# A change to a kernel

A Trainium2 kernel in raw Bass. Each change is traced through the code before it is run; then its result is given, and at the end why.

## The inputs

From the reference program:

~~~python
kernel_name = 'mk_xattn_ffn_d1_seqx_r2_a4c3f5'
~~~

The reference program's inputs, by name, type and shape:

~~~text
x: float32 [16, 256, 512]
ctx_768: float32 [16, 256, 384]
L0_xattn_ln1_g: float32 [512]
L0_xattn_ln1_b: float32 [512]
L0_xattn_ln2_g: float32 [384]
L0_xattn_ln2_b: float32 [384]
L0_xattn_Wq: float32 [512, 512]
L0_xattn_bq: float32 [512]
L0_xattn_Wk: float32 [384, 512]
L0_xattn_bk: float32 [512]
L0_xattn_Wv: float32 [384, 512]
L0_xattn_bv: float32 [512]
L0_xattn_Wo: float32 [512, 512]
L0_xattn_bo: float32 [512]
L0_ffn_fast_b: float32 [16, 16]
L0_ffn_w_fc: float32 [2048, 512]
L0_ffn_w_proj: float32 [512, 2048]
L0_ffn_u: float32 [2048, 16]
L0_ffn_v: float32 [16, 512]
L0_ffn_gate: float32 []
~~~

## The kernel

This version passes the check below. Parts that the changes do not touch are left out, as marked.

~~~python
from contextlib import ExitStack
import concourse.bass as bass
from concourse import mybir
P = 128
ALU = mybir.AluOpType
# ... lines 6 to 11 stand in the diff
HI, LO = 0, 1
STEP = 2.0 ** -24
EPS = 1e-5
TILES = 4
TOK = TILES * P
NFF = 16
# ... lines 18 to 27 stand in the diff
def units_before(b, kept):
    if b < 0:
        return 0
    return b * sum(map(kept, BODY)) + sum(map(kept, FIRST))
def count(b, unit, kept=lambda u: True):
# ... lines 33 to 39 stand in the diff
    return count(b, unit, on_act)
# ... lines 41 to 47 stand in the diff
        return ("G0", "H0", "G1", "H1")[n % 4]
    return f"G{(n if n < 4 else n + 1) % 2}"
def bank_before(b, unit):
    seq, bank = unit_list(b), bank_of(b, unit)
    for u in reversed(seq[:seq.index(unit)]):
# ... lines 53 to 120 left out
    kind, _, n = word.partition(":")
# ... lines 122 to 128 left out
PROLOGUE = {
# ... lines 130 to 132 left out
        "ring:19 ring:20 ring:21 ring:22 ring:23 ring:24 ring:25 ring:26 ring:27 ring:28 ring:29 ring:30 ring:31 next "
    ).split(),
    "pe": (
# ... lines 136 to 142 stand in the diff
    "act": (
        "wqT:0 vecs wqT:2 abs:0 abs:1 wqT:3 g2 abs:2 tb Wo abs:4 abs:5 M:0 abs:6 M:1 nx0 wvT:0 store:0 store:1 nx1 "
        "wvT:1 abs:8 store:2 M:2 n1T:0 abs:9 n1T:1 nx2 store:3 store:4 abs:10 wvT:2 store:5 wvo:0 nx3 abs:12 n1T:2 "
        "nc0 abs:13 wvo:1 n1T:3 nc1 abs:14 store:6 abs:16 wvo:2 store:7 store:8 n2T:0 n2T:1 nc2 abs:17 abs:18 nc3 "
# ... lines 147 to 152 left out
    "dve": (
        "wqT:1 bqacc abs:3 bq:0 wkT:0 wkT:1 invert:0 wkT:2 xs01 xs23 abs:7 round:0 round:1 M:0 round:2 round:3 "
        "invert:1 M:1 round:4 round:5 round:6 coacc M:2 round:7 cs01 n1T:0 n1T:1 cs23 abs:11 abs:15 invert:2 round:8 "
# ... lines 156 to 167 stand in the diff
    steps = []
    for word in PROLOGUE[engine]:
        b = 0 if word.startswith("B.") else -1
        kind, _, n = word.removeprefix("B.").partition(":")
        if kind in JOB_KINDS:
# ... lines 173 to 177 left out
JOBS = [(word.partition(":")[0], int(word.partition(":")[2])) for word in PROLOGUE["pe"]
        if word.partition(":")[0] in JOB_KINDS]
def mk_xattn_ffn(nc, x, ctx_768, ln1_g, ln1_b, ln2_g, ln2_b, Wq, bq, Wk, bk, Wv, bv, Wo, bo,
                 fast_b, w_fc, w_proj, u, v, gate, out):
    NB, S, D = x.shape
    DC = ctx_768.shape[2]
    E = Wq.shape[1]
    HID = w_fc.shape[0]
    RK = fast_b.shape[0]
    KD, KC, KE = D // P, DC // P, E // P
    NG = NB * S // TOK
# ... lines 189 to 193 left out
    with ExitStack() as stack:
        def sb(name, shape, dt=F32, where=stack):
            return where.enter_context(nc.sbuf_tensor(name, shape, dt))
        def sem(name):
            return stack.enter_context(nc.semaphore(name))
        ident = sb("ident", [P, P])
        identh = sb("identh", [P, P], FP16)
        tbias = sb("tbias", [P, KC])
        scf = sb("scf", [P, NFF])
        inverse = sb("inverse_scales", [P, 2, 4])
        spc = sb("spc", [P, KD])
# ... lines 205 to 207 left out
        NV = 2 * KD + 2 * KC + KE
# ... lines 209 to 222 left out
        mhalf = sb("mhalf", [P, TILES])
# ... lines 224 to 234 left out
        projT = sb("projT", [P, NFF, D], F32R)
        M = sb("M", [P, 2, KD, DC], F32R)
# ... lines 237 to 242 left out
        FB = sb("FB", [P, KD, P], F32R)
# ... lines 244 to 270 left out
        ones = sb("ones", [P, P], F32, setup)
        bvrep = sb("bvrep", [P, KE, P], F32, setup)
        u_s = sb("u_s", [P, NFF, RK], F32, setup)
# ... lines 274 to 276 left out
        def under(name, shape, dt=F32):
            with ExitStack() as below_it:
                return sb(name, shape, dt, below_it)
        raw_of = [None, under("odd_halves", [P, 2, KD, TOK])]
        hi16_of = [None, under("odd_hi16", [P, KD, TOK], FP16)]
# ... lines 282 to 288 stand in the diff
        n1_rows = under("n1_rows", [P, TILES, D])
        pT = sb("pT", [P, 2, 2, 2, S], F32R)
        raw_of[0] = under("even_halves", [P, 2, KD, TOK])
        hi16_of[0] = under("even_hi16", [P, KD, TOK], FP16)
# ... lines 293 to 299 stand in the diff
        banks = {n: stack.enter_context(nc.psum_tensor(n, [P, 512], F32))
                 for n in ("G0", "G1", "H0", "H1", "O0", "O1", "O2", "O3")}
        g2_full, g2_made = sem("ln2_gains_in_PSUM"), sem("ln2_gains_made")
        rows_cleared = sem("rows_cleared")
        lowrank_in = sem("lowrank_in")
        vrows_in, vrows_turned, vcols_made = sem("vector_rows_in"), sem("vector_rows_turned"), sem("vector_columns_made")
# ... lines 306 to 311 stand in the diff
        x_in_s, ctx_in_s = sem("x_loaded"), sem("ctx_loaded")
        ring_in = [sem(f"ring{i}_in") for i in range(8)]
        stored = sem("stored")
# ... lines 315 to 318 left out
        job_act = sem("job_act")
        job_dve = sem("job_dve")
        own = sem("dve_chain")
        pool_own = sem("pool_chain")
        abs_done, abs_by_dve = sem("abs_sums_by_ScalarE"), sem("abs_sums_by_VectorE")
        scales_made, inverted = sem("scales_made"), sem("scales_inverted")
        tern_turned = sem("tern_turned")
        act_stored = sem("pieces_stored")
        u_scaled, uhi_made, unat_made = sem("u_scaled"), sem("u_hi_made"), sem("unat_made")
# ... lines 328 to 331 left out
        unit_full = sem("unit_full")
        unit_act = sem("unit_act")
        unit_dve = sem("unit_dve")
# ... lines 335 to 349 left out
        relu_made = sem("relu_made")
        square_made = sem("square_made")
        sqhi_made = sem("square_hi_made")
        sqlo_made = sem("square_lo_made")
        down_full = sem("down_full")
# ... lines 355 to 361 left out
        def job_count(n, engine):
            return sum(engine in job_engines(i) for i in range(n + 1))
        def job_read(e, n):
            last = job_engines(n)[-1]
            e.wait_ge(job_act if last == "act" else job_dve, job_count(n, last))
        def run_bodies(steps, engine):
# ... lines 368 to 370 left out
            for b in range(NG):
                steps(b, body_steps(b, engine))
        block = stack.enter_context(nc.Block())
        FBp = FB[:, :, :].rearrange("p k (a h n) -> p k a h n", a=2, h=2)
# ... lines 375 to 380 stand in the diff
        u4 = u_s[:, :, :].unsqueeze(2).broadcast_to([P, NFF, 4, RK])
        def block_of(blocks, rows, i, q):
            return (blocks[32 * q:32 * q + 32, i, :, :, :].rearrange("p t k n -> p (t k) n"),
                    rows[32 * i:32 * i + 32, :, :].rearrange("p t (k n) -> p (t k) n", n=P)[:, :, 32 * q:32 * q + 32])
        def piece_place(j):
# ... lines 386 to 388 left out
            return projT[:, 4 * q:4 * q + 4, t * P:(t + 1) * P]
        def piece_stored(e, j):
            e.wait_ge(act_stored, j + 1)
        def sums_by(engine, pieces):
# ... lines 393 to 400 stand in the diff
        def _(sp):
            def ring_load(k):
                src = (w_fc.rearrange("(k p) d -> k p d", p=P)[k] if k < NFF
                       else w_proj.rearrange("(t p) (c d) -> t p c d", p=P, d=D)[(k - NFF) // 4][:, k % 4, :])
# ... lines 405 to 409 left out
            def load_ctx(b):
                if b < 0:
                    sp.wait_ge(unit_full, n_full(b, ("n2T", 3)))
# ... lines 413 to 490 left out
        def _(pool):
# ... lines 492 to 503 left out
            def plink(ins):
                done["n"] += 1
                ins.then_inc(pool_own, 1)
                pool.wait_ge(pool_own, done["n"])
            def steps(b, todo, odd=None):
                g = b + 1
                par = 0 if b < 0 else (odd + 1) % 2 if odd is not None else (b + 1) % 2
                for st in todo:
# ... lines 512 to 541 left out
                    elif st[0] == "scale":
# ... lines 543 to 546 left out
                        if j < 4:
                            sc = scf[:, 4 * j:4 * j + 4]
                            nc.gpsimd.tensor_scalar(sc, asum[:, j, :], 1.0 / D, EPS, ALU.mult, ALU.max
                                                    ).then_inc(scales_made, 1)
                        else:
                            sc = spc[:, j - 4:j - 3]
                            plink(nc.gpsimd.tensor_tensor(psum4[:, 0:2], asum[:, j, 0:2], asum[:, j, 2:4], ALU.add))
# ... lines 554 to 559 stand in the diff
                            pool.wait_ge(job_dve, job_count(JOBS.index(("co", 0)), "dve"))
                            pool.wait_ge(tb_made, KC)
                        elif b == 0:
# ... lines 563 to 567 left out
                        for t in range(TILES) if st == "residual" else st[1:]:
                            nc.gpsimd.tensor_tensor(x2[par][:, t, :], xb[:, t, :], crow[:, :],
                                                    ALU.add).then_inc(res_made, 1)
            run_bodies(steps, "pool")
            for t in range(3):
                pool.wait_ge(y_made, 4 * (NG - 1) + t + 1)
                nc.gpsimd.tensor_tensor(x2[1][:, t, :], x2[1][:, t, :], ybuf[t], ALU.add).then_inc(y_added, 1)
        @block.scalar
        def _(act):
# ... lines 577 to 603 left out
            def unit(b, un):
# ... lines 605 to 622 left out
                elif kind == "n1T":
                    if b < 0 and t == 0:
                        job_read(act, JOBS.index(("wkT", KC - 1)))
                    nc.scalar.activation(group_of[0][:, HI, :, cols], wide, ACT.Copy).then_inc(unit_act, 1)
                elif kind == "n2T":
                    if b < 0 and t == 0:
                        act.wait_ge(tb_products, KC)
                    nc.scalar.activation(n2T[:, HI, :, cols], wide[:, 0:KC, :], ACT.Copy).then_inc(unit_act, 1)
                elif kind == "t":
                    if b < 0 and t == 0:
                        act.wait_ge(tb_made, KC)
                    nc.scalar.activation(tT[:, HI, t, :], bank[:, :], ACT.Identity, bias=tbias[:, t:t + 1]
                                         ).then_inc(unit_act, 1)
                elif kind == "w":
                    nc.scalar.activation(tT[:, HI, t, :], bank[:, :], ACT.Copy).then_inc(unit_act, 1)
                elif kind == "pT":
                    nc.scalar.activation(pT[:, HI, t, :, :], bank[:, :].rearrange("p (j q) -> p j q", j=2),
                                         ACT.Copy).then_inc(unit_act, 1)
# ... lines 641 to 663 stand in the diff
                        if g == 0 and t >= 2:
                            act.wait_ge(unit_full, n_full(b, ("n1T", t - 2)))
                        elif g > 0 and t == 0:
                            act.wait_ge(unit_full, n_full(g - 2, ("w", 2)))
                        if t == 0:
                            act.wait_ge(in_rstd_made, 2 * g + 1)
                        nc.scalar.activation(nrm[:, t % 2, :] if g == 0 else n1_rows[:, t, :], xb[:, t, :], ACT.Identity,
                                             scale=xrs[:, t:t + 1], bias=xnm[:, t:t + 1]).then_inc(n1_made, 1)
                    elif kind[:4] == "n1hi":
                        k = int(kind[4])
                        raw, halves = raw_of[(b + 1) % 2], group_of[(b + 1) % 2]
                        act.wait_ge(n1raw_made, KD * b + k + 1)
                        nc.scalar.activation(halves[:, HI, k, :], raw[:, LO, k, :], ACT.Copy).then_inc(n1hi_made, 1)
# ... lines 677 to 719 left out
                    elif kind == "vecs":
                        act.wait_ge(vrows_turned, 1)
                        nc.scalar.activation(vcols[:, :], banks["G1"][:, 0:NV], ACT.Copy).then_inc(vcols_made, 1)
                    elif kind == "g2":
                        act.wait_ge(g2_full, 1)
                        nc.scalar.activation(g2row, banks["G0"][:, 0:DC], ACT.Copy).then_inc(g2_made, 1)
                    elif kind == "uhi":
# ... lines 727 to 736 stand in the diff
                        nc.scalar.activation(sprow[:, :], banks["O0"][:, :], ACT.Copy).then_inc(sprow_made, 1)
                    elif kind == "store":
                        act.wait_ge(tern_turned, j + 1)
# ... lines 740 to 746 left out
        def _(dve):
            chain = {"n": 0}
            def link(ins):
                chain["n"] += 1
                ins.then_inc(own, 1)
                dve.wait_ge(own, chain["n"])
# ... lines 753 to 755 left out
            def job(n):
# ... lines 757 to 789 left out
                elif kind == "fb":
                    dve.wait_ge(job_act, job_count(n, "act"))
                    nc.vector.tensor_tensor(FBp[:, :, :, LO, :], fb_of(bank), FBp[:, :, :, HI, :], ALU.subtract
                                            ).then_inc(job_dve, 1)
            def unit(b, un):
# ... lines 795 to 798 left out
                if kind == "s":
                    dve.wait_ge(unit_full, n_full(b, un))
                    link(nc.vector.tensor_reduce(rowmax[:, t:t + 1], bank[:, 0:S], AX_X, ALU.max))
# ... lines 802 to 807 stand in the diff
                    here = x2[cur["par"]]
                    nc.vector.scalar_tensor_tensor(out=here[:, t, :], in0=bank[:, :], scalar=rinv[:, t:t + 1],
                                                   in1=here[:, t, :], op0=ALU.mult, op1=ALU.add
                                                   ).then_inc(unit_dve, 1)
                    dve.wait_ge(unit_dve, n_dve(b, un))
                    link_to_aggr(nc.vector.bn_stats(nst[:, t, :], here[:, t, :]))
                    link(nc.vector.bn_aggr(nmv[:, t, :], nst[:, t, :]))
                    nc.vector.tensor_scalar(nrs[:, t:t + 1], nmv[:, t, 1:2], EPS, None, ALU.add).then_inc(var_made, 1)
                    return
                dve.wait_ge(unit_act, n_act(b, un))
                if kind == "x":
                    nc.vector.tensor_tensor(group_of[0][:, LO, :, cols], wide, hi16_of[0][:, :, cols], ALU.subtract
                                            ).then_inc(unit_dve, 1)
# ... lines 821 to 841 left out
            def evacuate(g, t, cols=slice(0, D)):
                if g == NG - 1:
                    dve.wait_ge(down_full, NFF * g + NFF - 4 + t + 1)
                elif t == 0:
                    dve.wait_ge(down_full, NFF * (g + 1))
# ... lines 847 to 850 left out
            def steps(b, todo, odd=None):
                first = b < 0
                g = b + 1
# ... lines 854 to 860 stand in the diff
                        rows = group_of[(b + 1) % 2]
                        nc.vector.tensor_tensor(rows[:, LO, j, 0:DC], ctxb[:, j, :], rows[:, HI, j, 0:DC],
# ... lines 863 to 869 left out
                    elif kind[:4] == "n1lo":
                        k = int(kind[4])
                        raw, halves = raw_of[(b + 1) % 2], group_of[(b + 1) % 2]
# ... lines 873 to 892 left out
                    elif kind[:3] == "xlo":
                        k = int(kind[3])
                        raw, halves = raw_of[(b + 1) % 2], group_of[(b + 1) % 2]
# ... lines 896 to 925 left out
                    elif kind[:2] in ("xs", "cs"):
# ... lines 927 to 931 left out
                        for t in (0, 1) if part == "01" else (2, 3):
                            last = nc.vector.bn_stats(stats[:, t, :], src[:, t, :])
                        if part == "23":
                            link_to_aggr(last)
                            for t in range(TILES):
                                last = nc.vector.bn_aggr(means[:, t, :], stats[:, t, :])
                            link(last)
                            scale, shift = (1.0 + EPS, EPS * EPS) if what == "x" else (1.0, EPS)
# ... lines 940 to 942 left out
                    elif kind[:2] == "nX":
# ... lines 944 to 948 left out
                        nc.vector.tensor_scalar(rows, x2[cur["par"]][:, t, :], nmv[:, t, 0:1], nrs[:, t:t + 1],
                                                ALU.subtract, ALU.mult).then_inc(xn_made, 1)
# ... lines 951 to 958 left out
                    elif kind == "sq":
                        dve.wait_ge(relu_made, NFF * b + j + 1)
                        nc.vector.tensor_tensor(rbuf[:, j % 2, :], rbuf[:, j % 2, :], rbuf[:, j % 2, :], ALU.mult
# ... lines 962 to 968 stand in the diff
                        sc = scf[:, 4 * j:4 * j + 4] if j < 4 else spc[:, j - 4:j - 3]
                        nc.vector.reciprocal(inverse[:, j % 2, 0:4 if j < 4 else 1], sc).then_inc(inverted, 1)
                    elif kind == "round":
# ... lines 972 to 976 left out
                        nc.vector.tensor_scalar(rounded[:, j % 8, :], wring[:, gr % 2, i, :], inverse[:, gr % 2, row],
                                                STEP, ALU.mult, ALU.mult).then_inc(rounded_made, 1)
                    elif kind == "abs":
# ... lines 980 to 985 stand in the diff
                        link(nc.vector.reciprocal(urs[:, :], scf[:, :]))
                        link(nc.vector.tensor_scalar(urs[:, :], urs[:, :], gatec[:, 0:1], None, ALU.mult))
                        nc.vector.tensor_tensor(u_s[:, :, :], u_s[:, :, :],
                                                urs[:, :].unsqueeze(2).broadcast_to([P, NFF, RK]), ALU.mult
                                                ).then_inc(u_scaled, 1)
                    elif kind == "residual":
                        dve.wait_ge(x_in_s, 16)
                        dve.wait_ge(job_dve, job_count(JOBS.index(("co", 0)), "dve"))
                        dve.wait_ge(tb_made, KC)
                        nc.vector.tensor_tensor(x2[0][:, j, :], xb[:, j, :], crow[:, :], ALU.add).then_inc(res_made, 1)
# ... lines 996 to 1008 left out
        def _(pe):
            pe.wait_ge(ident_made, 1)
            def job(n):
# ... lines 1012 to 1037 left out
                elif kind == "wvo":
# ... lines 1039 to 1041 left out
                    for k in range(KE):
                        mm = pe.matmul(bank[:, :], WvT[:, k, c * P:(c + 1) * P], Wo_s[:, k, :],
                                       start=(k == 0), stop=(k == KE - 1))
                elif kind == "co":
                    job_read(pe, JOBS.index(("wvo", KC - 1)))
                    mm = pe.matmul(bank[:, :], ones[:, :], bvrep[:, :, :].rearrange("p k n -> p (k n)"),
                                   start=True, stop=True)
                elif kind == "fb":
                    pe.wait_ge(lowrank_in, 16 * 7)
                    for k in range(KD):
                        mm = pe.matmul(bank[:, k * 64:(k + 1) * 64], v_s[:, k * P:(k + 1) * P],
                                       fbT4[:, :, :].rearrange("s i r -> s (i r)"), start=True, stop=True)
                mm.then_inc(job_full, 1)
            def products(bank, pairs, first=True, last=True):
                for i, (w, m) in enumerate(pairs):
                    mm = pe.matmul(bank, w, m, start=(first and i == 0), stop=(last and i == len(pairs) - 1))
                return mm
            THREE = [(HI, HI), (HI, LO), (LO, HI)]
            def unit(b, un):
# ... lines 1061 to 1067 left out
                elif before:
                    if before[1][0] == "s":
                        pe.wait_ge(unit_act, n_act(*before))
                    else:
                        pe.wait_ge(unit_dve, n_dve(*before))
# ... lines 1073 to 1076 left out
                if kind in ("x", "n1T", "n2T"):
                    src, made = {"x": (nrm[:, t % 2, :], xn_made), "n1T": (nrm[:, t % 2, :], n1_made),
                                 "n2T": (ctxb[:, t, :], n2_made)}[kind]
# ... lines 1080 to 1085 stand in the diff
                    pe.wait_ge(xhi32_made, 2 * TILES + KD * b)
                    if b == 0:
                        job_read(pe, JOBS.index(("fb", 0)))
                        products(bank[:, :], highs, last=False)
                        pe.wait_ge(unit_dve, n_dve(-1, ("x", 3)))
                        mm = products(bank[:, :], [(FB[:, k, :], xnT[:, LO, k, :]) for k in range(KD)], first=False)
                    else:
                        products(bank[:, :], highs, last=False)
                        pe.wait_ge(xlo_made, KD * b)
                        mm = products(bank[:, :], [(FB[:, k, :], xnT[:, LO, k, :]) for k in range(KD)], first=False)
                elif kind == "t":
                    if b < 0 and t == 0:
                        job_read(pe, JOBS.index(("M", KD - 1)))
                    n1T = group_of[(b + 1) % 2]
# ... lines 1100 to 1103 left out
                    mm = products(bank[:, :], [(M[:, w, k, cols], n1T[:, m, k, :]) for k in range(KD) for w, m in THREE])
                elif kind == "s":
# ... lines 1106 to 1110 left out
                    mm = products(bank[:, 0:S], [(tT[:, w, k, cols], n2T[:, m, k, c * S:(c + 1) * S])
                                                 for k in range(KC) for w, m in THREE])
                elif kind == "w":
# ... lines 1114 to 1116 left out
                    if t == 0 and b < 0:
# ... lines 1118 to 1124 left out
                        mm = products(bank[:, S:2 * S], [(n2rows[:, HI, 2 + j, cols], pT[:, LO, 1, j, :])
                                                         for j in range(2)], first=False)
                    else:
                        if t == 0:
                            pe.wait_ge(unit_dve, n_dve(b, ("pT", 1)))
                        for c in range(2):
                            mm = products(bank[:, c * S:(c + 1) * S],
                                          [(n2rows[:, w, 2 * c + j, cols], pT[:, m, c, j, :])
                                           for j in range(2) for w, m in THREE])
                elif kind == "pT":
                    pe.wait_ge(unit_act, n_act(b, ("s", 2 * t + 1)))
                    for j in range(2):
                        for q in range(2):
                            mm = pe.transpose(bank[:, j * S + q * P:j * S + (q + 1) * P],
                                              pbuf[:, 2 * t + q, j * P:(j + 1) * P], ident[:, :])
                elif kind == "a":
                    if t == 0 and b < 0:
# ... lines 1142 to 1145 left out
                        pe.wait_ge(unit_dve, n_dve(b, ("w", 2)))
                        mm = products(bank[:, :], [(tT[:, LO, k, cols], Wvo[:, HI, k, :]) for k in range(KC)],
                                      first=False)
                    else:
                        if t == 0:
                            pe.wait_ge(unit_dve, n_dve(b, ("w", 2)))
                        mm = products(bank[:, :], [(tT[:, w, k, cols], Wvo[:, m, k, :]) for k in range(KC)
                                                   for w, m in THREE])
                mm.then_inc(unit_full, 1)
# ... lines 1155 to 1162 stand in the diff
                            piece_stored(pe, PIECES - 4 + k)
# ... lines 1164 to 1179 stand in the diff
                        pe.wait_ge(unit_dve, n_dve(-1, ("x", 1)))
                        pe.wait_ge(unit_act, n_act(-1, ("x", 3)))
                    else:
                        pe.wait_ge(unit_dve, n_dve(-1, ("x", 3)))
# ... lines 1184 to 1189 left out
            def low_rank(b, j, stop):
                if j == 0:
                    pe.wait_ge(unit_dve, n_dve(b, ("L", 0)))
                    if b == 0:
                        pe.wait_ge(ut_stored, 4)
                latest["pass"] = pe.matmul(banks[f"H{j % 2}"][:, :], uT[:, j * P:(j + 1) * P], tstack[:, :],
                                           start=False, stop=stop)
                latest["half"] = LO
# ... lines 1198 to 1204 stand in the diff
                        job(j)
                    elif kind in ("up", "main"):
                        if b > 0 or j >= 2:
                            pe.wait_ge(relu_made, NFF * b + j - 1)
                        if b == 0:
                            piece_stored(pe, j)
                        halves = order_of_halves() if kind == "up" and j > 0 else (HI, LO)
# ... lines 1212 to 1216 left out
                        if kind == "up":
                            done(up_full)
                    elif kind == "rank":
                        low_rank(b, j, stop=True)
# ... lines 1221 to 1230 stand in the diff
                            pe.wait_ge(identh_made, 1)
                        turn_free(j)
                        if j >= 23:
                            pe.wait_ge(ut_stored, min(j - 22, 4))
                        for k in range(4):
                            cols = slice(k * P, (k + 1) * P)
                            mm = pe.matmul(banks[f"O{j % 4}"][:, cols], rounded[:, j % 8, cols], identh[:, :],
                                           start=True, stop=True)
                        mm.then_inc(tern_turned, 1)
                    elif kind == "vecs":
                        pe.wait_ge(vrows_in, 16 * 5)
                        pe.transpose(banks["G1"][:, 0:NV], vrows[:, :], ident[0:NV, 0:NV]).then_inc(vrows_turned, 1)
                        for k in range(KC):
                            row = 2 * KD + k
                            mm = pe.matmul(banks["G0"][:, k * P:(k + 1) * P], ident[0:NV, row:row + 1].broadcast_to([NV, P]),
                                           vrows[:, :], start=True, stop=True)
                        mm.then_inc(g2_full, 1)
                    elif kind == "ut":
# ... lines 1249 to 1251 left out
                        for i in range(4):
                            mm = pe.transpose(banks[f"O{(j + 23) % 4}"][:, i * P:(i + 1) * P],
                                              unat[:, 4 * j + i, :, :].rearrange("p i r -> p (i r)"), ident[:, :])
                        mm.then_inc(ut_full, 1)
                    elif kind == "sprow":
                        pe.wait_ge(diag_made, 1)
                        piece_stored(pe, PIECES - 4)
                        for t in range(KD):
                            mm = pe.matmul(banks["O0"][:, t * P:(t + 1) * P], ones[:, :], bvrep[:, t, :],
                                           start=True, stop=True)
# ... lines 1262 to 1273 stand in the diff
_OUTS = [((16, 256, 512), 'float32')]
def kernel(**inputs):
    import numpy as _np
# ... lines 1277 to 1292 left out
~~~

## The check

Each version is built for the chip and then run in the instruction-level simulator with its race detector on. The run must end, and the outputs must be finite and agree with the reference within bounds. A version can fail by a data race, a semaphore race, a deadlock, NaN or inf, wrong values, a read of memory that it has not written, or a refusal by the build. The simulator fills memory that was never written with NaN and refuses most reads of bytes that still belong to an earlier tile.

## Change 1, to the kernel above

~~~diff
--- before.py
+++ after.py
@@ -6,6 +6,7 @@
 ACT = mybir.ActivationFunctionType
 F32 = mybir.dt.float32
 F32R = mybir.dt.float32r
+I32 = mybir.dt.int32
 BF16 = mybir.dt.bfloat16
 FP16 = mybir.dt.float16
 AX_X = mybir.AxisListType.X
@@ -18,10 +19,12 @@
 GROUPS = 8
 PIECES = 2 * NFF
 FIRST_LATE = NFF - 3
+CREST = 60.0
 ATTENTION = ([("n1T", t) for t in range(4)] + [("n2T", t) for t in range(4)]
              + [("t", 0), ("t", 1), ("t", 2), ("s", 0), ("s", 1), ("s", 2), ("pT", 0), ("s", 3), ("pT", 1),
                 ("w", 0), ("w", 1), ("w", 2), ("a", 0), ("a", 1), ("a", 2), ("a", 3)])
-FIRST = ATTENTION + [("x", 0), ("x", 1), ("x", 2), ("x", 3)]
+RANGE = [("q", 0), ("q", 1)]
+FIRST = ATTENTION[:16] + RANGE + ATTENTION[16:] + [("x", 0), ("x", 1), ("x", 2), ("x", 3)]
 BODY = [("L", 0)] + ATTENTION[8:]
 def unit_list(b):
     return FIRST if b < 0 else BODY
@@ -33,7 +36,7 @@
     seq = unit_list(b)
     return units_before(b, kept) + sum(map(kept, seq[:seq.index(unit) + 1]))
 def on_act(unit):
-    return unit[0] != "a"
+    return unit[0] not in ("a", "q")
 def n_full(b, unit):
     return count(b, unit)
 def n_act(b, unit):
@@ -41,7 +44,9 @@
 def n_dve(b, unit):
     return count(b, unit)
 def bank_of(b, unit):
-    n = unit_list(b).index(unit)
+    if unit[0] == "q":
+        return f"{'GH'[unit[1]]}0"
+    n = [u for u in unit_list(b) if u not in RANGE].index(unit)
     if b >= 0:
         return f"G{n % 2}"
     if n >= 8:
@@ -136,7 +141,7 @@
         "wqT:0 wqT:1 vecs wqT:2 wqT:3 bq:0 wkT:0 wkT:1 wkT:2 M:0 M:1 turn:0 turn:1 wvT:0 turn:2 turn:3 n1T:0 wvT:1 "
         "M:2 turn:4 wvT:2 turn:5 turn:6 n1T:1 wvo:0 n1T:2 wvo:1 n1T:3 wvo:2 turn:7 turn:8 n2T:0 turn:9 turn:10 n2T:1 "
         "turn:11 turn:12 co:0 n2T:2 M:3 n2T:3 fb:0 turn:13 turn:14 turn:15 t:0 t:1 t:2 turn:16 turn:17 turn:18 "
-        "turn:19 turn:20 s:0 s:1 s:2 turn:21 pT:0 s:3 ut:0 ut:1 ut:2 turn:22 pT:1 w:0 w:1 w:2 turn:23 turn:24 ut:3 "
+        "turn:19 turn:20 s:0 s:1 s:2 turn:21 pT:0 s:3 q:0 ut:0 ut:1 ut:2 turn:22 q:1 pT:1 w:0 w:1 w:2 turn:23 turn:24 ut:3 "
         "a:0 a:1 a:2 a:3 turn:25 x:0 turn:26 turn:27 turn:28 x:1 x:2 turn:29 turn:30 x:3 sprow B.main:0 B.L:0 B.main:1 "
         "B.rank:0 turn:31 B.rank:1 B.up:2 "
     ).split(),
@@ -156,12 +161,12 @@
         "wvo:0 round:9 n1T:2 round:10 n1T:3 round:11 wvo:1 invert:3 round:12 wvo:2 n2T:0 round:13 n2T:1 co:0 round:14 "
         "round:15 residual:0 abs:19 n2T:2 M:3 n2T:3 invert:4 residual:1 round:16 uprep round:17 round:18 round:19 "
         "abs:23 residual:2 t:0 ulo invert:5 round:20 residual:3 round:21 fb:0 t:1 t:2 round:22 n2:0 round:23 abs:27 "
-        "s:0 s:1 n2:1 invert:6 s:2 round:24 n2:2 round:25 pT:0 s:3 abs:31 n2:3 round:26 round:27 pT:1 B.xs01 B.xs23 "
-        "w:0 w:1 invert:7 w:2 round:28 B.cs01 round:29 a:0 a:1 nX0 a:2 a:3 nX1 nX2 round:30 nX3 x:0 x:1 x:2 x:3 "
+        "s:0 s:1 n2:1 invert:6 s:2 round:24 n2:2 round:25 widest pT:0 s:3 q:0 abs:31 n2:3 round:26 round:27 q:1 pT:1 B.xs01 B.xs23 "
+        "root w:0 w:1 invert:7 w:2 round:28 B.cs01 round:29 a:0 a:1 nX0 a:2 a:3 nX1 nX2 round:30 nX3 x:0 x:1 x:2 x:3 "
         "B.cs23 round:31 B.L:0 B.sq:0 B.lo:0 B.sq:1 B.lo:1 "
     ).split(),
     "pool": (
-        "scale:0 tb xs23 scale:1 scale:2 cs23 scale:3 scale:4 scale:5 scale:6 scale:7 B.xs23 a:0 a:1 a:2 a:3 x32:0 x32:1 x32:2 x32:3 B.cs23 "
+        "scale:0 tb xs23 scale:1 scale:2 cs23 scale:3 scale:4 scale:5 peaks scale:6 power bound scale:7 B.xs23 rescale a:0 a:1 a:2 a:3 x32:0 x32:1 x32:2 x32:3 B.cs23 "
     ).split(),
 }
 def prologue_steps(engine):
@@ -282,7 +287,9 @@
         odd = sb("odd_group", [P, 2, KD, TOK], F32R)
         x_blocks = under("x_blocks", [P, 4, TILES, KD, 32])
         n2T_raw = under("n2T_halves", [P, 2, KC, TOK])
+        n2T_hi16 = under("late_square_hi", [P, KC, TOK], FP16)
         n2T = sb("n2T", [P, 2, KC, TOK], F32R)
+        late_hi = n2T_hi16
         n1_blocks = under("n1_blocks", [P, 4, TILES, KD, 32])
         tT = sb("tT", [P, 2, KC, TOK], F32R)
         n2_blocks = under("n2_blocks", [P, 4, TILES, KC, 32])
@@ -293,7 +300,19 @@
         even = sb("even_group", [P, 2, KD, TOK], F32R)
         group_of = [even, odd]
         rbuf = sb("rbuf", [P, 2, TOK])
-        qbuf = sb("qbuf", [P, 2, 2, TOK], F32R)
+        square_hi = sb("square_hi", [P, 2, TOK], FP16)
+        square_lo = sb("square_lo", [P, 2, TOK], F32R)
+        peaks = sb("peaks_of_squares", [P, NFF, RK])
+        pair = sb("pair_of_peaks", [P, 2, NFF])
+        power = sb("power_of_FB", [P, KD, 16])
+        widest = sb("widest", [P, 2])
+        crest = sb("crest", [P, 4])
+        fsq = sb("power_of_FB_rows", [P, 1])
+        bound = sb("bound", [P, 2])
+        root = sb("root", [P, 2])
+        scf2 = sb("scf_of_scaled_squares", [P, NFF])
+        spc2 = sb("spc_of_scaled_squares", [P, KD])
+        sb("rest_of_the_line", [P, 512 - 256 - 32 - 64 - 2 - 4 - 1 - 2 - 2 - NFF - KD])
         x2b = sb("x2b", [P, TILES, D])
         x2 = [x2a, x2b]
         Wo_s = x2a
@@ -306,6 +325,9 @@
         bq_in, bo_in = sem("bq_in"), sem("bo_in")
         rounded_made = sem("rounded_made")
         sprow_made = sem("sprow_made")
+        peaks_made, power_made = sem("peaks_of_squares_made"), sem("power_of_FB_made")
+        widest_made = sem("widest_made")
+        bound_made, root_made, rescaled = sem("bound_of_squares_made"), sem("root_made"), sem("scales_rescaled")
         wq_in = [sem(f"wq{c}_in") for c in range(KD)]
         wk_in = [sem(f"wk{c}_in") for c in range(KC)]
         wv_in, wo_in = sem("wv_in"), sem("wo_in")
@@ -375,6 +397,7 @@
         def fb_of(bank):
             return bank[:, 0:KD * 64].rearrange("p (k a n) -> p k a n", k=KD, a=2)
         fc16 = fcT[:, :, :].bitcast(BF16).rearrange("p k (n h) -> p k n h", h=2)[:, :, :, 1]
+        pc16 = projT[:, :, :].bitcast(BF16).rearrange("p n (d h) -> p n d h", h=2)[:, :, :, 1]
         def xhi32(g, k):
             return group_of[(g + 1) % 2 if k < 2 else g % 2][:, HI, 2 + k % 2, :]
         unat4 = unat[:, :, :, :].rearrange("p n (i h) r -> p n i h r", h=2)
@@ -393,8 +416,8 @@
             return sum(f"abs:{j}" in PROLOGUE[engine] for j in range(pieces))
         def squares(b, j):
             if b == NG - 1 and j >= FIRST_LATE:
-                return n2T[:, :, j - FIRST_LATE, :]
-            return qbuf[:, j % 2, :, :]
+                return late_hi[:, j - FIRST_LATE, :], n2T[:, LO, j - FIRST_LATE, :]
+            return square_hi[:, j % 2, :], square_lo[:, j % 2, :]
         def piece_bank(j):
             return banks[f"O{j % 4}"][:, :].rearrange("p (k n) -> p k n", k=4)
         @block.sync
@@ -554,6 +577,48 @@
                             plink(nc.gpsimd.tensor_tensor(psum4[:, 2:3], psum4[:, 0:1], psum4[:, 1:2], ALU.add))
                             nc.gpsimd.tensor_scalar(sc, psum4[:, 2:3], 1.0 / HID, EPS, ALU.mult, ALU.max
                                                     ).then_inc(scales_made, 1)
+                    elif st == "peaks":
+                        pool.wait_ge(scales_made, 4)
+                        pool.wait_ge(u_scaled, 1)
+                        plink(nc.gpsimd.tensor_tensor(peaks[:, :, :], u_s[:, :, :],
+                                                      scf[:, :].unsqueeze(2).broadcast_to([P, NFF, RK]), ALU.mult))
+                        nc.gpsimd.tensor_tensor(peaks[:, :, :], peaks[:, :, :], peaks[:, :, :], ALU.mult
+                                                ).then_inc(pool_own, 1)
+                        done["n"] += 1
+                        plink(nc.gpsimd.tensor_tensor(pair[:, 1, :], scf[:, :], scf[:, :], ALU.mult))
+                        for n in (8, 4, 2, 1):
+                            last = nc.gpsimd.tensor_tensor(pair[:, 0, :].unsqueeze(2) if n == 1 else peaks[:, :, 0:n],
+                                                           peaks[:, :, 0:n], peaks[:, :, n:2 * n], ALU.add)
+                            if n > 1:
+                                plink(last)
+                        last.then_inc(peaks_made, 1)
+                    elif st == "power":
+                        pool.wait_ge(job_act, job_count(JOBS.index(("fb", 0)), "act"))
+                        high = FB[:, :, 0:RK]
+                        plink(nc.gpsimd.tensor_tensor(power[:, :, :], high, high, ALU.mult))
+                        for n in (2, 1):
+                            plink(nc.gpsimd.tensor_tensor(power[:, 0:n, :], power[:, 0:n, :], power[:, n:2 * n, :], ALU.add))
+                        for n in (8, 4, 2, 1):
+                            last = nc.gpsimd.tensor_tensor(fsq[:, :] if n == 1 else power[:, 0, 0:n],
+                                                           power[:, 0, 0:n], power[:, 0, n:2 * n], ALU.add)
+                            if n > 1:
+                                plink(last)
+                        last.then_inc(power_made, 1)
+                    elif st == "bound":
+                        pool.wait_ge(unit_dve, n_dve(b, ("q", 1)))
+                        plink(nc.gpsimd.tensor_scalar(bound[:, 0:1], crest[:, 0:1], crest[:, 2:3], 1.0 / CREST,
+                                                      ALU.mult, ALU.mult))
+                        plink(nc.gpsimd.tensor_scalar(bound[:, 0:1], crest[:, 1:2], D / CREST, bound[:, 0:1],
+                                                      ALU.mult, ALU.add))
+                        nc.gpsimd.tensor_tensor(bound[:, 1:2], bound[:, 0:1], mhalf[:, 0:1], ALU.pow
+                                                ).then_inc(bound_made, 1)
+                    elif st == "rescale":
+                        pool.wait_ge(root_made, 1)
+                        pool.wait_ge(scales_made, 8)
+                        nc.gpsimd.tensor_scalar(scf2[:, :], scf[:, :], root[:, 0:1], None, ALU.mult
+                                                ).then_inc(rescaled, 1)
+                        nc.gpsimd.tensor_scalar(spc2[:, :], spc[:, :], root[:, 1:2], root[:, 1:2], ALU.mult, ALU.mult
+                                                ).then_inc(rescaled, 1)
                     elif st == "residual" or st[0] == "residual":
                         pool.wait_ge(x_in_s, 16 * (g + 1))
                         if b < 0:
@@ -641,23 +706,23 @@
             def steps(b, todo, odd=None):
                 for st in todo:
                     kind, j = st if isinstance(st, tuple) else (st, None)
-                    if kind in ("x", "L", "n1T", "n2T", "t", "s", "w", "pT", "a"):
+                    if kind in ("x", "L", "n1T", "n2T", "t", "s", "w", "pT", "a", "q"):
                         unit(b, st)
                     elif kind == "up":
                         act.wait_ge(up_full, NFF * b + j + 1)
                         if b == 0 and j == 0:
-                            act.wait_ge(scales_made, 8)
+                            act.wait_ge(rescaled, 2)
                         if not (b == 0 and j < 2):
                             act.wait_ge(sqlo_made, NFF * b + j - 1)
                         nc.scalar.activation(rbuf[:, j % 2, :], banks[f"H{j % 2}"][:, :], ACT.Relu,
-                                             scale=scf[:, j:j + 1]).then_inc(relu_made, 1)
+                                             scale=scf2[:, j:j + 1]).then_inc(relu_made, 1)
                     elif kind == "hi":
                         act.wait_ge(square_made, NFF * b + j + 1)
                         if b == 0 and j == 1:
                             act.wait_ge(sprow_full, 1)
                         elif not (b == 0 and j == 0) and not (b == NG - 1 and j >= FIRST_LATE):
                             act.wait_ge(down_full, NFF * b + j - 1)
-                        nc.scalar.activation(squares(b, j)[:, HI, :], rbuf[:, j % 2, :], ACT.Copy
+                        nc.scalar.activation(squares(b, j)[HI], rbuf[:, j % 2, :], ACT.Copy
                                              ).then_inc(sqhi_made, 1)
                     elif kind[:2] == "nx":
                         t, g = int(kind[2]), b + 1 + (kind[-1] == "+")
@@ -727,10 +792,10 @@
                         act.wait_ge(u_scaled, 1)
                         nc.scalar.activation(unat4[:, :, :, HI, :].bitcast(F32R), u4, ACT.Copy).then_inc(uhi_made, 1)
                     elif kind == "diag":
-                        act.wait_ge(scales_made, 8)
+                        act.wait_ge(rescaled, 2)
                         job_read(act, JOBS.index(("co", 0)))
                         for t in range(KD):
-                            last = nc.scalar.activation(bvrep[:, t, :], ident[:, :], ACT.Copy, scale=spc[:, t:t + 1])
+                            last = nc.scalar.activation(bvrep[:, t, :], ident[:, :], ACT.Copy, scale=spc2[:, t:t + 1])
                         last.then_inc(diag_made, 1)
                     elif kind == "sprow_out":
                         act.wait_ge(sprow_full, 1)
@@ -802,6 +867,15 @@
                     nc.vector.tensor_scalar(nmax[:, t:t + 1], rowmax[:, t:t + 1], -SM, None, ALU.mult
                                             ).then_inc(unit_dve, 1)
                     return
+                if kind == "q":
+                    dve.wait_ge(unit_full, n_full(b, un))
+                    if t == 0:
+                        link(nc.vector.tensor_reduce(crest[0:2, 3:4], bank[0:2, 0:P], AX_X, ALU.max))
+                        nc.vector.tensor_scalar(root[0:2, :], ident[0:2, 0:2], crest[0:2, 3:4], None, ALU.mult
+                                                ).then_inc(unit_dve, 1)
+                    else:
+                        nc.vector.tensor_copy(crest[:, 0:3], bank[:, 0:3]).then_inc(unit_dve, 1)
+                    return
                 if kind == "a":
                     dve.wait_ge(unit_full, n_full(b, un))
                     dve.wait_ge(res_made, 4 * (b + 1) + t + 1)
@@ -854,7 +928,7 @@
                 cur["par"] = 0 if first else (odd + 1) % 2 if odd is not None else (b + 1) % 2
                 for st in todo:
                     kind, j = st if isinstance(st, tuple) else (st, None)
-                    if kind in ("x", "L", "n1T", "n2T", "t", "s", "w", "pT", "a"):
+                    if kind in ("x", "L", "n1T", "n2T", "t", "s", "w", "pT", "a", "q"):
                         unit(b, st)
                     elif kind == "n2":
                         dve.wait_ge(n2hi_made, 4 * (b + 1) + j + 1)
@@ -962,7 +1036,7 @@
                                                 ).then_inc(square_made, 1)
                     elif kind == "lo":
                         dve.wait_ge(sqhi_made, NFF * b + j + 1)
-                        nc.vector.tensor_tensor(squares(b, j)[:, LO, :], rbuf[:, j % 2, :], squares(b, j)[:, HI, :],
+                        nc.vector.tensor_tensor(squares(b, j)[LO], rbuf[:, j % 2, :], squares(b, j)[HI],
                                                 ALU.subtract).then_inc(sqlo_made, 1)
                     elif kind == "invert":
                         dve.wait_ge(scales_made, j + 1)
@@ -980,6 +1054,14 @@
                         dve.wait_ge(ring_in[j % 8], 16 * (j // 8 + 1))
                         nc.vector.tensor_reduce(asum[:, j // 4, j % 4:j % 4 + 1], wring[:, j // 4 % 2, j % 4, :], AX_X,
                                                 ALU.add, apply_absolute_value=True).then_inc(abs_by_dve, 1)
+                    elif kind == "root":
+                        dve.wait_ge(bound_made, 1)
+                        link(nc.vector.tensor_scalar(root[:, 0:1].bitcast(I32), bound[:, 1:2].bitcast(I32), 0x7F800000, None,
+                                                     ALU.bitwise_and))
+                        nc.vector.reciprocal(root[:, 1:2], root[:, 0:1]).then_inc(root_made, 1)
+                    elif kind == "widest":
+                        dve.wait_ge(peaks_made, 1)
+                        nc.vector.tensor_reduce(widest[:, :], pair[:, :, :], AX_X, ALU.max).then_inc(widest_made, 1)
                     elif kind == "uprep":
                         dve.wait_ge(lowrank_in, 16 * 7)
                         dve.wait_ge(scales_made, 4)
@@ -1080,6 +1162,14 @@
                     pe.wait_ge(made, 4 * (b + 1) + t + 1)
                     for k in range(KC if kind == "n2T" else KD):
                         mm = pe.transpose(bank[:, k * P:(k + 1) * P], src[:, k * P:(k + 1) * P], ident[:, :])
+                elif un == ("q", 0):
+                    pe.wait_ge(widest_made, 1)
+                    mm = pe.transpose(bank[0:2, 0:P], widest[:, :], ident[:, :])
+                elif un == ("q", 1):
+                    pe.wait_ge(power_made, 1)
+                    pe.wait_ge(unit_dve, n_dve(b, ("q", 0)))
+                    pe.matmul(bank[:, 0:2], ones[0:2, :], root[0:2, :], start=True, stop=True)
+                    mm = pe.matmul(bank[:, 2:3], ones[:, :], fsq[:, :], start=True, stop=True)
                 elif kind == "L":
                     xnT = group_of[b % 2]
                     highs = [(FB[:, k, :], xhi32(b, k)) for k in range(KD)]
@@ -1155,8 +1245,13 @@
             def turn_free(j):
                 if j >= 4:
                     piece_stored(pe, j - 4)
+            latest = {"pass": None, "half": LO}
+            def order_of_halves():
+                return (latest["half"], 1 - latest["half"])
+            def done(full):
+                latest["pass"].then_inc(full, 1)
             def down(b, j):
-                pe.wait_ge(sqlo_made, NFF * b + j + 1)
+                pe.wait_ge(sqhi_made, NFF * b + j + 1)
                 if j == 0:
                     if b == 0:
                         for k in range(4):
@@ -1164,16 +1259,16 @@
                         pe.wait_ge(sprow_made, 1)
                     else:
                         pe.wait_ge(y_made, 4 * b)
-                for t in range(TILES):
-                    for h in (HI, LO):
-                        mm = pe.matmul(banks[f"O{t}"][:, :], qbuf[:, j % 2, h, t * P:(t + 1) * P], projT[:, j, :],
-                                       start=(j == 0 and h == HI), stop=(j == NFF - 1 and h == LO))
-                mm.then_inc(down_full, 1)
-            latest = {"pass": None, "half": LO}
-            def order_of_halves():
-                return (latest["half"], 1 - latest["half"])
-            def done(full):
-                latest["pass"].then_inc(full, 1)
+                halves = order_of_halves()
+                for h in halves:
+                    if h == LO:
+                        pe.wait_ge(sqlo_made, NFF * b + j + 1)
+                    for t in range(TILES):
+                        latest["pass"] = pe.matmul(
+                            banks[f"O{t}"][:, :], squares(b, j)[h][:, t * P:(t + 1) * P], (pc16, projT)[h][:, j, :],
+                            start=(j == 0 and h == halves[0]), stop=(j == NFF - 1 and h == halves[1]))
+                latest["half"] = halves[1]
+                done(down_full)
             def up_half(b, j, h, start, stop):
                 if b == 0 and j == 0:
                     if h == HI:
@@ -1198,7 +1293,7 @@
             def steps(b, todo, odd=None):
                 for st in todo:
                     kind, j = st if isinstance(st, tuple) else (st, None)
-                    if kind in ("x", "L", "n1T", "n2T", "t", "s", "w", "pT", "a"):
+                    if kind in ("x", "L", "n1T", "n2T", "t", "s", "w", "pT", "a", "q"):
                         unit(b, st)
                         latest["half"] = LO
                     elif kind == "job":
@@ -1221,10 +1316,8 @@
                         done(up_full)
                     elif kind == "down":
                         down(b, j)
-                        latest["half"] = LO
                     elif kind == "down-":
                         down(b - 1, j)
-                        latest["half"] = LO
                     elif kind == "turn":
                         pe.wait_ge(rounded_made, j + 1)
                         if j == 0:
@@ -1262,12 +1355,15 @@
                         mm.then_inc(sprow_full, 1)
             run_bodies(steps, "pe")
             for t in range(TILES):
-                for j in range(NFF - 4, NFF):
-                    pe.wait_ge(sqlo_made, NFF * (NG - 1) + j + 1)
-                    for h in (HI, LO):
-                        mm = pe.matmul(banks[f"O{t}"][:, :], squares(NG - 1, j)[:, h, t * P:(t + 1) * P], projT[:, j, :],
-                                       start=False, stop=(j == NFF - 1 and h == LO))
-                mm.then_inc(down_full, 1)
+                halves = order_of_halves() if t > 0 else (HI, LO)
+                for h in halves:
+                    for j in range(NFF - 4, NFF):
+                        pe.wait_ge((sqhi_made, sqlo_made)[h], NFF * (NG - 1) + j + 1)
+                        latest["pass"] = pe.matmul(
+                            banks[f"O{t}"][:, :], squares(NG - 1, j)[h][:, t * P:(t + 1) * P], (pc16, projT)[h][:, j, :],
+                            start=False, stop=(j == NFF - 1 and h == halves[1]))
+                latest["half"] = halves[1]
+                done(down_full)
 _INS = ['x', 'ctx_768', 'L0_xattn_ln1_g', 'L0_xattn_ln1_b', 'L0_xattn_ln2_g', 'L0_xattn_ln2_b', 'L0_xattn_Wq',
         'L0_xattn_bq', 'L0_xattn_Wk', 'L0_xattn_bk', 'L0_xattn_Wv', 'L0_xattn_bv', 'L0_xattn_Wo', 'L0_xattn_bo',
         'L0_ffn_fast_b', 'L0_ffn_w_fc', 'L0_ffn_w_proj', 'L0_ffn_u', 'L0_ffn_v', 'L0_ffn_gate']
~~~

### Trace

1. Hunks in order.
 - `I32` is added. `CREST` and `RANGE` are added, and `FIRST` gains `q:0` and `q:1` after `ATTENTION[:16]`.
 - `on_act` excludes "q"; `bank_of` puts q0 in G0 and q1 in H0.
 - PE, DVE and Pool word lists gain q, widest, root, peaks, power, bound, rescale.
 - `n2T_hi16` aliases n2T; `qbuf` is split into `square_hi`, `square_lo`, ten small tiles and a filler.
 - Six semaphores are added; `pc16` is a BF16 view of projT; `squares` returns a pair.
 - Pool gets four steps. Act uses `scf2`, `spc2` and waits `rescaled` 2. DVE gets q, root, widest.
 - PE gets q0 and q1; `down` and the tail use fp16 highs and a changing order of halves.

2. Unit numbering. ATTENTION[:16] ends with s3: four n1T, four n2T, t0-2, s0-2, pT0, s3. PE has `pT:0 s:3 q:0 ... q:1 pT:1`, and DVE has the same unit order, so `n_full` and `n_dve` counts follow the issue order. Act has no q, and `on_act` removes it from `n_act`. The q branch on DVE returns before `dve.wait_ge(unit_act, ...)`. BODY uses `ATTENTION[8:]`, so it is unchanged.

3. Banks. With RANGE left out of `n`, t0=8 is G0, t1 H0, t2 G1, s0 H1, s1 G0, s2 H0, pT0 G1, s3 H1, pT1=16 G0, w0 H0. The predecessor of q0 is s1, and of q1 is s2; both give `unit_act` waits. The predecessor of pT1 is q0 and of w0 is q1, giving `unit_dve` waits. Could PE write G0 while DVE reads q0? The `unit_dve` wait on q0 closes it.

4. q values. PE transposes `widest` [128,2] into G0[0:2,0:128]. DVE reduces to `crest[0:2,3:4]` under `link`, which waits, then scales `ident[0:2,0:2]` into `root[0:2,:]`. PE q1 waits `unit_dve` for q0, then multiplies `ones[0:2,:]` by that diagonal: columns 0 and 1 hold the two maxima on every partition. The second matmul also has start=True in the same bank. Does it destroy columns 0:2? The Trainium skill's PSUM page says a first matmul clears bits, not data, and nothing accumulates here. Columns 0:3 are all written before DVE copies them.

5. Pool `peaks`. It waits `scales_made` 4 and `u_scaled`. The first product is plinked; the second increments `pool_own` and raises `done`; the third plink waits for both. Halving with n=8,4,2,1 is plinked except at n=1, which writes `pair[:,0,:]` and increments `peaks_made`. `pair[:,1,:]` was covered by the earlier wait. RK is 16, as the 64 columns per k of `fb` with i=4 give.

6. `power`. FB's 128 columns are (a,h,n) with n=32, so columns 0:16 are high halves. The wait is `job_act` for fb, whose DVE part writes only LO from HI. The halvings are plinked, then `fsq` is signalled. All 64 `power` words are written first.

7. `bound` and `root`. Pool waits `unit_dve` for q1, and bound = crest0·crest2/60 + crest1·512/60, then pow −0.5. DVE masks the exponent bits through I32 views. Is the immediate exact? The Vector operands page says a raw-bit-mode immediate is a raw pattern; 0x7F800000 is also 255·2^23, exact as fp32. The reciprocal follows a `link`. DVE's later write of `root` follows PE's read, because DVE q1 waited `unit_full`.

8. Scale algebra. `scf2 = scf·root` multiplies squares by root²; `spc2 = spc·(1/root)²` undoes it, exactly, since root is a power of two. Could an fp16 square overflow? With normalised |x|² near 512, the ternary row term is at most 512·512·scf², over a bound of 512·scf²/60, so about 30720. The low-rank term has the same form; the squared sum is at most doubled, about 61440, below 65504. The low half holds the remainder in F32R.

9. Deadlock over the new chain. DVE: uprep, abs:23, invert:5, ..., invert:6, widest, pT:0, s:3, q:0, abs:31, round:26-27, q:1, pT:1, B.xs23, root. Pool: scale:5 (abs 20-23), peaks (uprep earlier), scale:6 (abs:27 earlier), power (fb), bound (q:1), scale:7 (abs:31 earlier), B.xs23, rescale (root). Pool's bound waits nothing after root. invert:7, needing `scales_made` 8, stands after root, and scale:7 does not wait for root. PE reaches q1 needing turn:22, hence round:22, which DVE issues before q:0. round:27 needs slot 3 freed by turn:19, which PE issues before s:0. No cycle in the printed words.

10. Act's `diag` and `up` now wait for rescaled 2, which needs Act's pT:1 through DVE. Does `diag` stand after pT:1 on Act? That part of the Act list is left out. `up` belongs to the body. The question stays open.

11. Space and overlay. The old qbuf was 8192 bytes: 2048 words. The new parts are square_hi 512 words, square_lo 1024, then 256+32+64+2+4+1+2+2+16+4 = 383, and filler 129: 2048 words. Growth is nil unless padded. `ones`, `bvrep` and `u_s` come from `setup`; the small tiles are written while those are live. Do the last 512 words lie on one of them? The allocations between are left out; the printed lines show no overlap.

12. `down`. It waits `sqhi_made`, and `sqlo_made` before the LO pass. start is true at j=0 for the first half of each t only; stop at j=15 on the last. `latest["pass"]` is the t=3 matmul of the last half, and TensorE matmuls complete in program order by its skill page, so `down_full` covers both halves. Reuse trips: hi j waits `down_full` j−1, so trip 5's slot 1 is free of trip 3. rbuf reuse still waits `sqlo_made`. Every down increments once, as before.

13. Late squares, j=13,14,15, index 0,1,2 of KC=3. `late_hi` takes 3072 bytes from n2T's base, inside its 6144-byte HI half, and the low parts use the LO half: disjoint. The tail waits `sqhi_made` or `sqlo_made` per j before each read, then increments once per t. `evacuate` expects 16g+12+t+1: matches. `done` and `order_of_halves` are defined before use.

14. Operands. `pc16` takes the upper 16 bits of ternary F32 words, exact in bf16, and the stored pieces are awaited at j=0. The fp16 stationary with bf16 moving operand is neither fp32 side mixed; the low half pairs F32R with F32R. Pool touches no PSUM in its four steps: crest is copied to SBUF first.

15. Forecast. Nothing printed fails on any schedule. The riskiest new access is the small tiles in qbuf's old place during the prologue, with Act's diag position next, both resting on left-out lines. The riskiest printed one, pT1 writing G0 after q0, is closed by the `unit_dve` wait. A pass is the forecast.

Verdict before the run: it passes the check (chance of passing: 71 in 100).

### Result

The version read memory that it had not written, or went out of bounds.

~~~text
RuntimeError: Attempt to read data for sbuf tensor u_s (id: 65) accessed memory that's potentially conflicting with
  - peaks_of_squares (line 201, 
~~~

## Trying a fix

The message says that a read of `u_s` met bytes now written as `peaks_of_squares`; it is cut after that name. `u_s` belongs to `setup`, and the new `peaks` tile in the old `qbuf` space lies over some of it. `peaks` waits only for `scales_made` 4 and `u_scaled` 1. On VectorE, `uprep` and `abs:23` come before `residual:2 t:0 ulo invert:5`, and `abs:23` lets Pool pass `scale:5`. Pool can therefore write `peaks` before `ulo`, whose left-out body likely reads `u_s`; ScalarE's printed `uhi` reads it too. The wait on `u_scaled` orders the producer but no reader. With the tile kept in place, a repair must put the first write to `peaks` after both readers. `uhi_made` covers ScalarE, and `inverted` 6 comes from `invert:5`, after `ulo`. Both counts are printed, and moving the tile would meet bytes whose owners are left out.

~~~diff
--- before.py
+++ after.py
@@ -580,5 +580,6 @@
                     elif st == "peaks":
                         pool.wait_ge(scales_made, 4)
-                        pool.wait_ge(u_scaled, 1)
+                        pool.wait_ge(uhi_made, 1)
+                        pool.wait_ge(inverted, 6)
                         plink(nc.gpsimd.tensor_tensor(peaks[:, :, :], u_s[:, :, :],
                                                       scf[:, :].unsqueeze(2).broadcast_to([P, NFF, RK]), ALU.mult))
~~~

Both readers finish before Pool writes `peaks`, and only its own first product reads `u_s` afterwards. `invert:5` needs `scale:5`, which Pool issues earlier, so the new wait closes no printed cycle; later inversions need `scale:6`, issued after it. No space is added. The remaining risks are a left-out dependency, a partial overlap inside that first product, and another small tile lying over a live `setup` tensor. A pass is somewhat more likely than not. Chance of passing: 66 in 100.

The patched version passed the check.

The run confirms that `peaks` behind `uhi_made` 1 and `inverted` 6 clears the refusal; the patched version was not run on a chip. The patch cures the fault and keeps the change's layout, but neither wait was tested alone. That `ulo` is a reader was guessed from left-out lines. Waiting for `invert:5` orders slightly more than `ulo` needs. The first product of `peaks` still reads `u_s` and writes bytes that, by the message, the two tensors share; no wait can part the two inside one instruction, and the addresses that would show its reads stay ahead of its writes are not printed.

## Why change 1 failed

The rule comes from the check: most reads are refused when their bytes now belong to another tensor. Before the change these bytes were part of `qbuf`, first written in the body, where slot 1 waits `sprow_full`, so the setup tensors beneath were no longer in use.

A chip would likely be harmed (not run): a late reader would get peaks in place of `u_s` on the shared bytes.

The trace in hindsight. Step 11 went wrong. It asked the right question, "Do the last 512 words lie on one of them?", then answered "the printed lines show no overlap", taking unprinted addresses as an absence of overlap.

The printed code gave a strong sign. Act's `hi` at `b == 0 and j == 1` waits `sprow_full`, and `sprow` reads `ones` and `bvrep`, so slot 1 of `qbuf`, words 1024 to 2047, likely covered setup tensors. `ones` is 128 words, `bvrep` 512 (`KE` is 4, since `co` fills a 512-column bank) and `u_s` 256, 896 together, allocated in that order. If they begin in slot 1, they cannot all fit in its first 512 words, which became `square_lo` slot 1, and must run on into the words given to the small tiles. The base is not printed, so this is strong suspicion, not proof.

Step 5 checked the `pool_own` chain of `peaks` but not whose bytes its output took, nor whether `uhi` and `ulo` were done with `u_s`. The patched version keeps every tile in its place and passes, so sharing the bytes was not itself the fault; the missing order was. Step 15 named the right place as riskiest yet forecast a pass. The sum of step 11, 383 plus filler 129, is right.

To carry over. When a buffer that lay over dead setup tensors is cut into tiles written earlier, check each new tile's first write against the last reads of the setup tensors. A wait for the producer of those bytes does not cover their readers. A guard on the old buffer's first write, here `sprow_full`, hints at what lies beneath.
